# A change to a kernel

A Trainium2 kernel in raw Bass. Each change is traced through the code before it is run; then its result is given, and at the end why.

## The inputs

From the reference program:

~~~python
kernel_name = 'mk_adj_preln_d2_adj_r2_a414c7'
~~~

The reference program's inputs, by name, type and shape:

~~~text
x: float32 [32, 256, 384]
adj: float32 [32, 256, 256]
L0_gnn_W_left: float32 [2, 384, 384]
L0_gnn_W_right: float32 [2, 384, 384]
L0_gnn_W_lin: float32 [2, 384, 384]
L0_gnn_b_lin: float32 [2, 384]
L0_gnn_ln_a: float32 [2, 384]
L0_gnn_ln_b: float32 [2, 384]
L1_gnn_Wq: float32 [384, 384]
L1_gnn_Wk: float32 [384, 384]
L1_gnn_Wv: float32 [384, 384]
L1_gnn_bv: float32 [384]
L1_gnn_Wo: float32 [384, 384]
L1_gnn_bo: float32 [384]
~~~

## The kernel

This version passes the check below. Parts that the changes do not touch are left out, as marked.

~~~python
from contextlib import ExitStack
import concourse.bass as bass
from concourse import mybir
F32 = mybir.dt.float32
F32R = mybir.dt.float32r
ALU = mybir.AluOpType
ACT = mybir.ActivationFunctionType
AX = mybir.AxisListType
P = 128
GRAPHS, NODES, H = 32, 256, 384
LAYERS, HEADS = 2, 12
D = H // HEADS
KC = H // P
NB = NODES // P
HPC = P // D
PAIRS = HEADS * NB // 2
PPC = PAIRS // KC
EPS_PRE = 1e-5
EPS_STD = 1e-3
EPS_SUM = 1e-10
BIG = 3.4e38
TILE = {"T": 0, "G": NB, "H": NB + KC, "U": 2 * NB + KC, "X": 3 * NB + KC}
LAYER_TILES = 4 * NB + KC
SPLITS = NB + KC
PROJ = {("CT", 0): 0, ("CT", 1): 1, ("QK", 0): 2, ("QK", 1): 3, ("V", 0): 4, ("V", 1): 5, ("QK", 2): 6}
PROJ_SPLIT = {("CT", 0): 0, ("CT", 1): 1, ("QK", 0): 2, ("QK", 1): 3, ("QK", 2): 4}
OUT = {("O", 0): 0, ("O", 1): 1, ("O", 2): 2, ("Y", 0): 3, ("Y", 1): 4}
GNN_W = ["left0", "right0", "lin0", "left1", "right1", "lin1"]
WEIGHTS = GNN_W + ["q", "k", "v", "o"]
FIRST_WEIGHTS = 2
PROB_BUFS = 3
VECTORS = 8
SPREAD_DMAS = P // D
TENSOR_ORDER = (
    (2, "H", 1, 0), (3, "P", 1), (3, "P", 2), (2, "H", 1, 1), (3, "S", 6), (3, "P", 3), (2, "U", 1, 0),
    (2, "U", 1, 1), (3, "S", 7), (3, "O", 0), (3, "P", 4), (3, "P", 5), (3, "S", 8), (3, "S", 9), (2, "X", 1, 0),
    (2, "X", 1, 1), (1, "G", 0, 0), (3, "P", 6), (1, "G", 0, 1), (1, "G", 0, 2), (3, "P", 7), (1, "H", 0, 0),
    (1, "H", 0, 1), (1, "U", 0, 0), (2, "CT", 0), (2, "CT", 1), (1, "U", 0, 1), (3, "S", 10), (2, "QK", 0),
    (3, "O", 1), (3, "S", 11), (3, "P", 8), (1, "X", 0, 0), (1, "X", 0, 1), (3, "P", 9), (2, "QK", 1), (3, "P", 10),
    (3, "P", 11), (1, "T", 1, 0), (2, "V", 0), (3, "O", 2), (2, "S", 0), (2, "S", 1), (2, "V", 1), (1, "T", 1, 1),
    (3, "Y", 0), (3, "Y", 1), (0, "T", 0, 0), (2, "S", 2), (2, "P", 0), (1, "G", 1, 0), (2, "S", 3), (1, "G", 1, 1),
    (1, "G", 1, 2), (2, "S", 4), (0, "T", 0, 1), (2, "S", 5), (2, "QK", 2),
)
SCALAR_ORDER = (
    (3, "SC", 3), (3, "QK", 2), (3, "EX", 4), (3, "P", 1), (3, "P", 2), (3, "EX", 5), (3, "P", 3), (3, "SC", 4),
    (3, "SC", 5), (2, "E", 1, 0), (1, "T", 0, 0), (2, "E", 1, 1), (1, "T", 0, 1), (3, "EX", 6), (3, "P", 4),
    (3, "P", 5), (3, "EX", 7), (3, "SC", 6), (1, "G", 0, 0), (3, "EX", 8), (3, "O", 0), (3, "SC", 7), (3, "EX", 9),
    (1, "G", 0, 1), (3, "P", 6), (3, "P", 7), (1, "G", 0, 2), (2, "CT", 0), (2, "CT", 1), (1, "E", 0, 0),
    (3, "SC", 8), (1, "E", 0, 1), (2, "QK", 0), (3, "EX", 10), (3, "O", 1), (3, "P", 8), (3, "SC", 9),
    (3, "EX", 11), (3, "SC", 10), (3, "P", 9), (3, "SC", 11), (3, "P", 10), (3, "P", 11), (1, "T", 1, 0),
    (2, "QK", 1), (3, "O", 2), (2, "EX", 0), (1, "T", 1, 1), (2, "SC", 0), (2, "EX", 1), (2, "EX", 2),
    (1, "G", 1, 0), (2, "P", 0), (2, "EX", 3), (1, "G", 1, 1), (2, "SC", 1), (1, "G", 1, 2), (2, "SC", 2),
)
VECTOR_ORDER = (
    (3, "R", 3), (3, "S", 5), (3, "A", 4), (2, "G", 1, 2), (3, "A", 5), (3, "QK", 2), (0, "LNXa"), (3, "R", 4),
    (2, "H", 1, 0), (2, "H", 1, 1), (3, "S", 6), (3, "R", 5), (3, "A", 6), (2, "U", 1, 0), (2, "U", 1, 1),
    (3, "S", 7), (1, "T", 0, 0), (3, "A", 7), (3, "R", 6), (3, "S", 8), (1, "T", 0, 1), (2, "X", 1, 0), (3, "R", 7),
    (3, "S", 9), (2, "X", 1, 1), (2, "N", 1, 0), (1, "G", 0, 0), (2, "N", 1, 1), (1, "G", 0, 1), (2, "CLa"),
    (3, "O", 0), (1, "G", 0, 2), (2, "CNORM"), (1, "H", 0, 0), (1, "H", 0, 1), (1, "U", 0, 0), (2, "CT", 0),
    (2, "CT", 1), (3, "A", 8), (3, "R", 8), (1, "U", 0, 1), (3, "S", 10), (3, "A", 9), (3, "A", 10), (3, "R", 9),
    (2, "QK", 0), (3, "S", 11), (3, "A", 11), (3, "R", 10), (1, "X", 0, 0), (3, "R", 11), (1, "X", 0, 1),
    (1, "N", 0, 0), (1, "N", 0, 1), (1, "T", 1, 0), (2, "QK", 1), (2, "S", 0), (3, "O", 1), (3, "O", 2),
    (0, "LNXb"), (2, "S", 1), (2, "A", 0), (3, "Y", 0), (2, "R", 0), (2, "V", 0), (1, "T", 1, 1), (2, "A", 1),
    (2, "V", 1), (2, "R", 1), (2, "S", 2), (2, "A", 2), (2, "S", 3), (1, "G", 1, 0), (3, "Y", 1), (1, "G", 1, 1),
    (2, "A", 3), (2, "R", 2), (2, "S", 4),
)
GPSIMD_ORDER = (
    (2, "E", 1, 0), (2, "E", 1, 1), (3, "ACC"), (2, "X", 1, 0), (2, "X", 1, 1), (1, "MASK"), (2, "CLp"),
    (0, "LNXp"), (1, "E", 0, 0), (1, "E", 0, 1), (1, "X", 0, 0), (1, "X", 0, 1),
)
SYNC_ORDER = (
    (0, "ldx"), (3, "stack", 2), (4, "store"), (2, "ldres"), (1, "ldat"), (2, "stack", 0), (2, "ldac"), (0, "ldan"),
    (2, "stack", 1),
)
BANK = {
    ("G", 0, 0): 0, ("QK", 0): 0, ("S", 0): 0, ("T", 0, 0): 0, ("T", 1, 0): 0, ("G", 0, 2): 1, ("G", 1, 2): 1,
    ("O", 1): 1, ("P", 2): 1, ("S", 2): 1, ("S", 3): 1, ("U", 1, 1): 1, ("X", 1, 0): 1, ("Y", 0): 1, ("G", 1, 0): 2,
    ("O", 0): 2, ("S", 6): 2, ("U", 0, 1): 2, ("V", 0): 2, ("X", 0, 0): 2, ("CT", 1): 3, ("G", 0, 1): 3,
    ("P", 1): 3, ("P", 3): 3, ("P", 5): 3, ("QK", 1): 3, ("S", 11): 3, ("S", 4): 3, ("T", 1, 1): 3, ("H", 0, 0): 4,
    ("H", 1, 0): 4, ("O", 2): 4, ("P", 10): 4, ("S", 7): 4, ("S", 9): 4, ("Y", 1): 4, ("CT", 0): 5, ("G", 1, 1): 5,
    ("H", 1, 1): 5, ("P", 11): 5, ("P", 4): 5, ("P", 7): 5, ("S", 10): 5, ("S", 5): 5, ("X", 1, 1): 5, ("P", 6): 6,
    ("P", 8): 6, ("P", 9): 6, ("QK", 2): 6, ("S", 8): 6, ("U", 0, 0): 6, ("U", 1, 0): 6, ("V", 1): 6,
    ("H", 0, 1): 7, ("P", 0): 7, ("S", 1): 7, ("T", 0, 1): 7, ("X", 0, 1): 7,
}
BEHIND = max(s[0] for order in (TENSOR_ORDER, SCALAR_ORDER, VECTOR_ORDER, GPSIMD_ORDER, SYNC_ORDER) for s in order)
def steps_of(order, n):
    for behind, *step in order:
        g = n - behind
        if not isinstance(g, int) or 0 <= g < GRAPHS:
            yield g, tuple(step)
def tenant_before(n, at):
    bank = BANK[TENSOR_ORDER[at][1:]]
    for _ in range(2 * len(TENSOR_ORDER)):
        at -= 1
        if at < 0:
            at, n = len(TENSOR_ORDER) - 1, n - 1
        behind, *step = TENSOR_ORDER[at]
        g = n - behind
        if BANK[tuple(step)] == bank and (not isinstance(g, int) or 0 <= g < GRAPHS):
            return g, tuple(step)
    return None
def build(nc, x, adj, adj_t, w, vec, out):
    ctx = ExitStack()
    with ctx:
        def sb(name, shape, dt=F32):
            return ctx.enter_context(nc.sbuf_tensor(name, shape, dt))
        passed = ctx.enter_context(nc.semaphore("passed"))
        class Count:
            def __init__(self, name, per, unit=1):
                self.sem = ctx.enter_context(nc.semaphore(name))
                self.per, self.unit = per, unit
            def at(self, g, k):
                return g * (self.per * self.unit) + k * self.unit
            def due(self, g, k):
                value = self.at(g, k)
                return not isinstance(value, int) or value > 0
# ... lines 117 to 125 left out
        x_in = sb("x_in", [P, NB, H])
        adj_n = sb("adj_n", [P, NB, NODES])
        adj_tr = sb("adj_tr", [P, NB, NODES])
# ... lines 129 to 136 left out
        x1 = sb("x1", [P, NB, H])
# ... lines 138 to 146 left out
        adj_c = sb("adj_c", [P, NB, NODES])
# ... lines 148 to 152 left out
        acc = sb("acc", [P, NB, H])
# ... lines 154 to 168 left out
        banks = [ctx.enter_context(nc.psum_tensor(f"ps_bank{i}", [P, 512], F32)) for i in range(8)]
        vec_loaded = ctx.enter_context(nc.semaphore("vec_loaded"))
        pieces = [(k, c) for k in WEIGHTS for c in range(KC)]
        stages = [prob_t[:, :, :, :].rearrange("p a b c -> p (a b c)")[:, i * H:(i + 1) * H] for i in range(5)]
        piece_loaded = [ctx.enter_context(nc.semaphore(f"piece_loaded{i}")) for i in range(len(stages))]
        piece_hi = ctx.enter_context(nc.semaphore("piece_hi"))
        piece_lo = ctx.enter_context(nc.semaphore("piece_lo"))
        consts = ctx.enter_context(nc.semaphore("consts"))
        x_loaded = Count("x_loaded", 1, 16)
        xres_loaded = Count("xres_loaded", 1, 16)
        adjn_loaded = Count("adjn_loaded", 1, 16)
        adjt_loaded = Count("adjt_loaded", 1, 16)
        adjc_loaded = Count("adjc_loaded", 1, 16)
        out_stored = Count("out_stored", 1, 16)
# ... lines 183 to 185 left out
        def by_layer(name, per):
            return [Count(f"{name}{l}", per) for l in range(LAYERS)]
        mask_ready = Count("mask_ready", 1)
        gnn_full = by_layer("gnn_full", LAYER_TILES)
# ... lines 190 to 193 left out
        att_ready = by_layer("att_ready", NB)
# ... lines 195 to 200 left out
        h_next = by_layer("h_next", NB)
        c_chain = Count("c_chain", 5)
        c_rstd_ready = Count("c_rstd_ready", 1)
        c_normed = Count("c_normed", NB)
        acc_ready = Count("acc_ready", NB)
        proj_full = Count("proj_full", len(PROJ))
        proj_free = Count("proj_free", len(PROJ))
        out_full = Count("out_full", len(OUT))
        out_free = Count("out_free", len(OUT))
        proj_hi = Count("proj_hi", len(PROJ_SPLIT))
        spread = [Count("spread0", 2 * SPREAD_DMAS, 16), Count("spread1", SPREAD_DMAS, 16)]
        score_full = Count("score_full", PAIRS)
        score_free = Count("score_free", PAIRS)
        any_ready = Count("any_ready", PAIRS)
        exp_ready = Count("exp_ready", PAIRS)
        inv_ready = Count("inv_ready", PAIRS)
        scale_ready = Count("scale_ready", PAIRS)
        prob_ready = Count("prob_ready", PAIRS)
        pT_full = Count("pT_full", PAIRS)
        pT_free = Count("pT_free", PAIRS)
        out_hi = Count("out_hi", KC)
        def tile_index(kind, i):
            return TILE[kind] + i
        def node_cols(s):
            return slice((NB - 1 - s) * P, (NB - s) * P)
        def layer_before(g, l):
            return (g, 0) if l else (g - 1, 1)
        block = ctx.enter_context(nc.Block())
        @block.sync
        def _(sp):
            def load_piece(i):
                if i >= len(stages):
                    sp.wait_ge(piece_lo, i - len(stages) + 1)
                k, c = pieces[i]
                sp.dma_start(stages[i % len(stages)], w[WEIGHTS.index(k), c * P:(c + 1) * P, :])\
                    .then_inc(piece_loaded[i % len(stages)], 16)
            def load_x(g):
                l0_tiles = tile_index("T", NB)
                if gnn_full[0].due(g - 1, l0_tiles):
                    sp.wait_ge(gnn_full[0].sem, gnn_full[0].at(g - 1, l0_tiles))
                    sp.sem_inc(passed, 1)
                sp.dma_start(x_in[:, :, :], x[g].rearrange("(s p) h -> p s h", p=P)).then_inc(x_loaded.sem, 16)
            def load_adj_n(g):
                if mask_ready.due(g, 0):
                    sp.wait_ge(mask_ready.sem, mask_ready.at(g, 0))
                    sp.sem_inc(passed, 1)
                sp.dma_start(adj_n[:, :, :], adj[g].rearrange("(s p) j -> p s j", p=P)).then_inc(adjn_loaded.sem, 16)
            def load_adj_tr(g):
                if att_ready[1].due(g, 0):
                    sp.wait_ge(att_ready[1].sem, att_ready[1].at(g, 0))
                    sp.sem_inc(passed, 1)
                sp.dma_start(adj_tr[:, :, :], adj_t[g].rearrange("s p j -> p s j")).then_inc(adjt_loaded.sem, 16)
            def load_adj_c(g):
                if score_free.due(g, 0):
                    sp.wait_ge(score_free.sem, score_free.at(g, 0))
                    sp.sem_inc(passed, 1)
                sp.dma_start(adj_c[:, :, :], adj[g].rearrange("(s p) j -> p s j", p=P))\
                    .then_inc(adjc_loaded.sem, 16)
            def load_residual(g):
                if acc_ready.due(g, 0):
                    sp.wait_ge(acc_ready.sem, acc_ready.at(g, 0))
                    sp.sem_inc(passed, 1)
                    sp.wait_ge(c_normed.sem, c_normed.at(g, 0))
                    sp.sem_inc(passed, 1)
                sp.dma_start(x1[:, :, :], x[g].rearrange("(s p) h -> p s h", p=P)).then_inc(xres_loaded.sem, 16)
            def stack_parts(g, c):
                sp.wait_ge(proj_free.sem, proj_free.at(g, PROJ["QK", c] + 1))
                sp.sem_inc(passed, 1)
                h, pairs = ((g - 1, PAIRS), (g - 1, 2 * PPC), (g, PPC))[c]
                if score_full.due(h, pairs):
                    sp.wait_ge(score_full.sem, score_full.at(h, pairs))
                    sp.sem_inc(passed, 1)
                for d in range(P // D):
                    q_part, k_part = d % 2, 2 + d // 2
                    sp.dma_start(qk_stack[d * D:(d + 1) * D, c % 2, :, :, :].bitcast(F32),
                                 qk_parts[:, q_part:k_part + 1:k_part - q_part, :].bitcast(F32))\
                        .then_inc(spread[c % 2].sem, 16)
            def store_out(g):
                sp.wait_ge(out_free.sem, out_free.at(g, len(OUT)))
                sp.sem_inc(passed, 1)
                sp.dma_start(out[g].rearrange("(s p) h -> p s h", p=P), acc[:, :, :]).then_inc(out_stored.sem, 16)
            early = {("ldx",), ("ldan",), ("ldat",), ("ldres",)}
            def iteration(n):
                for g, step in steps_of(SYNC_ORDER, n):
                    kind = step[0]
                    if isinstance(g, int) and (g == 0 and step in early or g == 1 and kind == "ldx"):
                        continue
                    if kind == "ldx":
                        load_x(g)
                    elif kind == "ldan":
                        load_adj_n(g)
                    elif kind == "ldat":
                        load_adj_tr(g)
                    elif kind == "ldres":
                        load_residual(g)
                    elif kind == "ldac":
                        load_adj_c(g)
                    elif kind == "stack":
                        stack_parts(g, step[1])
                    elif kind == "store":
                        store_out(g)
            load_x(0)
            for i in range(3 * KC):
                load_piece(i)
            for i, t in enumerate([b_lin[0], b_lin[1], ln_a[0], ln_a[1], ln_b[0], ln_b[1], b_v, b_o]):
                sp.dma_start(t[:, :], vec[i:i + 1, :].to_broadcast([P, H])).then_inc(vec_loaded, 16)
            load_adj_n(0)
            load_adj_tr(0)
            load_residual(0)
            load_x(1)
            for i in range(3 * KC, len(pieces)):
                load_piece(i)
            for n in range(BEHIND + 1):
                iteration(n)
            with sp.Fori(BEHIND + 1, GRAPHS) as n:
                iteration(n)
            for n in range(GRAPHS, GRAPHS + BEHIND):
                iteration(n)
            sp.wait_ge(out_stored.sem, out_stored.at(GRAPHS, 0))
            sp.sem_inc(passed, 1)
        @block.gpsimd
        def _(pool):
            def build_masks(g):
                pool.wait_ge(adjn_loaded.sem, adjn_loaded.at(g, 1))
                pool.sem_inc(passed, 1)
                pool.wait_ge(adjt_loaded.sem, adjt_loaded.at(g, 1))
                pool.sem_inc(passed, 1)
                last_u = tile_index("U", NB)
                if gnn_free[1].due(g - 1, last_u):
                    pool.wait_ge(gnn_free[1].sem, gnn_free[1].at(g - 1, last_u))
                    pool.sem_inc(passed, 1)
                for b in range(NB):
                    pool.affine_select(out=mask[:, b, 0:P], in_=adj_tr[:, b, 0:P], compare_op=ALU.is_ge, fill=0.0,
                                       base=0, pattern=[[-1, P]], channel_multiplier=1)
                    src = adj_n[:, 0, P:2 * P] if b == 0 else adj_tr[:, 1, P:2 * P]
                    pool.tensor_scalar(mask[:, b, P:2 * P], src, 1.0, 0.0, ALU.mult, ALU.add)
                    last = pool.affine_select(out=mask[:, b, 2 * P:3 * P], in_=adj_n[:, b, b * P:(b + 1) * P],
                                              compare_op=ALU.is_ge, fill=0.0, base=-1, pattern=[[1, P]],
                                              channel_multiplier=-1)
                last.then_inc(mask_ready.sem, 1)
            def iteration(n):
                for g, step in steps_of(GPSIMD_ORDER, n):
                    kind = step[0]
                    if kind == "LNXp":
                        pool.wait_ge(x_chain.sem, x_chain.at(g, 5))
                        pool.tensor_tensor(x_rstd[:, :], x_var[:, :], power[:, 1, :], ALU.pow)\
                            .then_inc(x_rstd_ready.sem, 1)
                    elif kind == "CLp":
                        pool.wait_ge(c_chain.sem, c_chain.at(g, 5))
                        pool.tensor_tensor(c_rstd[:, :], c_var[:, :], power[:, 1, :], ALU.pow)\
                            .then_inc(c_rstd_ready.sem, 1)
                    elif kind == "ACC":
                        if isinstance(g, int) and g == 0:
                            pool.wait_ge(vec_loaded, 16 * VECTORS)
                        if out_stored.due(g, 0):
                            pool.wait_ge(out_stored.sem, out_stored.at(g, 0))
                        pool.wait_ge(h_next[1].sem, h_next[1].at(g, NB))
                        for s in range(NB):
                            pool.tensor_tensor(acc[:, s, :], x1[:, s, :], b_o[:, :], ALU.add)\
                                .then_inc(acc_ready.sem, 1)
                    elif kind == "MASK":
                        build_masks(g)
                    elif kind == "E":
                        _, l, j = step
                        pool.wait_ge(u_exp[l].sem, u_exp[l].at(g, j + 1))
                        pool.tensor_tensor(att[:, j, 0:NODES], att[:, j, 0:NODES], adj_tr[:, j, :], ALU.mult)\
                            .then_inc(att_ready[l].sem, 1)
                    elif kind == "X":
                        _, l, s = step
                        pool.wait_ge(z_stats[l].sem, z_stats[l].at(g, 2 * s + 2))
                        pool.tensor_tensor(std[:, s:s + 1], mean_var[:, s, 1:2], power[:, 0, 0:1], ALU.pow)\
                            .then_inc(z_std[l].sem, 1)
            pool.memset(power[:, 0, :], 0.5).then_inc(consts, 1)
            pool.memset(power[:, 1, :], -0.5).then_inc(consts, 1)
            pool.memset(h_lin[:, :, H:H + 2], 1.0).then_inc(consts, 1)
            pool.memset(ident[:, :], 0.0).then_inc(consts, 1)
            pool.wait_ge(consts, 4)
            pool.affine_select(out=ident[:, :], in_=ident[:, :], compare_op=ALU.not_equal, fill=1.0, base=0,
                               pattern=[[-1, P]], channel_multiplier=1).then_inc(consts, 1)
            for n in range(BEHIND + 1):
                iteration(n)
            with pool.Fori(BEHIND + 1, GRAPHS) as n:
                iteration(n)
            for n in range(GRAPHS, GRAPHS + BEHIND):
                iteration(n)
        @block.scalar
        def _(act):
            def split_piece(i):
                k, c = pieces[i]
                act.wait_ge(piece_loaded[i % len(stages)], 16 * (i // len(stages) + 1))
                act.activation(w_hi[k][:, c, :], stages[i % len(stages)], ACT.Copy).then_inc(piece_hi, 1)
            def iteration(n):
                for g, step in steps_of(SCALAR_ORDER, n):
                    kind = step[0]
                    if kind == "T":
                        _, l, s = step
                        h, m = layer_before(g, l)
                        last_u = tile_index("U", NB)
                        if gnn_full[m].due(h, last_u):
                            act.wait_ge(gnn_full[m].sem, gnn_full[m].at(h, last_u))
                        act.wait_ge(gnn_full[l].sem, gnn_full[l].at(g, tile_index("T", s) + 1))
                        tile = banks[BANK[step]]
                        act.activation(hT_hi[:, :, node_cols(s)], tile[:, 0:H].rearrange("p (c m) -> p c m", c=KC),
                                       ACT.Relu).then_inc(gnn_hi[l].sem, 1)
                    elif kind == "G":
                        _, l, c = step
                        act.wait_ge(gnn_full[l].sem, gnn_full[l].at(g, tile_index("G", c) + 1))
                        act.activation(g_hi[:, c, :], banks[BANK[step]][:, :], ACT.Copy).then_inc(gnn_hi[l].sem, 1)
                    elif kind == "E":
                        _, l, j = step
                        act.wait_ge(u_masked[l].sem, u_masked[l].at(g, j + 1))
                        act.activation(att[:, j, 0:NODES], att[:, j, 0:NODES], ACT.Exp, scale=float(H) ** -0.5)\
                            .then_inc(u_exp[l].sem, 1)
                    elif kind == "CT":
                        s = step[1]
                        if proj_full.due(g, 0):
                            act.wait_ge(proj_full.sem, proj_full.at(g, 0))
                        act.wait_ge(proj_full.sem, proj_full.at(g, PROJ[step] + 1))
                        act.activation(cT_hi[:, :, s * P:(s + 1) * P],
                                       banks[BANK[step]][:, 0:H].rearrange("p (c m) -> p c m", c=KC), ACT.Relu)\
                            .then_inc(proj_hi.sem, 1)
                    elif kind == "QK":
                        c = step[1]
                        h, half, copies = ((g - 1, 0, 2), (g, 0, 1), (g, 1, 1))[c]
                        if spread[half].due(h, SPREAD_DMAS * copies):
                            act.wait_ge(spread[half].sem, spread[half].at(h, SPREAD_DMAS * copies))
                        act.wait_ge(proj_full.sem, proj_full.at(g, PROJ[step] + 1))
                        tile = banks[BANK[step]]
                        act.activation(qk_parts[:, 0, :], tile[:, 0:NODES], ACT.Copy, scale=0.5 * float(H) ** -0.5)
                        act.activation(qk_parts[:, 2, :], tile[:, NODES:2 * NODES], ACT.Copy).then_inc(proj_hi.sem, 1)
                    elif kind == "EX":
                        k = step[1]
                        if pT_full.due(g, k + 1 - PROB_BUFS):
                            act.wait_ge(pT_full.sem, pT_full.at(g, k + 1 - PROB_BUFS))
                        act.wait_ge(score_free.sem, score_free.at(g, k + 1))
                        for i in range(2):
                            col = 2 * k + i
# ... lines 438 to 441 left out
                    elif kind == "SC":
                        k = step[1]
                        act.wait_ge(scale_ready.sem, scale_ready.at(g, k + 1))
                        for i in range(2):
                            col = 2 * k + i
# ... lines 447 to 449 left out
                    elif kind == "P":
# ... lines 451 to 453 left out
                        if k % PPC == 0 and out_full.due(h, done):
                            act.wait_ge(out_full.sem, out_full.at(h, done))
                        act.wait_ge(pT_full.sem, pT_full.at(g, k + 1))
                        act.activation(prob_t[:, :, 2 * pr:2 * pr + 2, qb * P:(qb + 1) * P],
                                       banks[BANK[step]][:, :].rearrange("p (a b m) -> p a b m", a=NB, b=2), ACT.Copy)\
                            .then_inc(pT_free.sem, 1)
                    elif kind == "O":
                        c = step[1]
                        if c == 0 and out_full.due(g, 0):
                            act.wait_ge(out_full.sem, out_full.at(g, 0))
                        act.wait_ge(out_full.sem, out_full.at(g, OUT[step] + 1))
                        act.activation(oT_hi[:, c, :], banks[BANK[step]][:, 0:NODES], ACT.Copy)\
                            .then_inc(out_hi.sem, 1)
# ... lines 467 to 475 left out
        def _(dve):
            def split_piece(i):
                k, c = pieces[i]
                dve.wait_ge(piece_hi, i + 1)
                dve.tensor_tensor(w_lo[k][:, c, :], stages[i % len(stages)], w_hi[k][:, c, :].bitcast(F32),
                                  ALU.subtract).then_inc(piece_lo, 1)
            def split_later_piece(i):
                k, c = pieces[i]
                dve.wait_ge(piece_loaded[i % len(stages)], 16 * (i // len(stages) + 1))
                dve.tensor_copy(w_hi[k][:, c, :], stages[i % len(stages)]).then_inc(piece_hi, 1)
                split_piece(i)
            def pre_norm_stats(g, src, st, mv, var, chain):
                for s in range(NB):
                    dve.bn_stats(st[:, s, :], src[:, s, :]).then_inc(chain.sem, 1)
                for s in range(NB):
                    dve.wait_ge(chain.sem, chain.at(g, s + 1))
                    dve.sem_inc(passed, 1)
                    dve.bn_aggr(mv[:, s, :], st[:, s, :]).then_inc(chain.sem, 1)
                dve.wait_ge(chain.sem, chain.at(g, 4))
                dve.tensor_scalar(var[:, :], mv[:, :, 1:2].rearrange("p s o -> p (s o)"), EPS_PRE, None, ALU.add)\
                    .then_inc(chain.sem, 1)
            def lo_relu(dst, tile, hi, cols, free):
                dve.scalar_tensor_tensor(out=dst[:, :, cols], in0=tile[:, 0:H].rearrange("p (c m) -> p c m", c=KC),
                                         scalar=0.0, in1=hi[:, :, cols].bitcast(F32),
                                         op0=ALU.max, op1=ALU.subtract).then_inc(free.sem, 1)
            def gnn_norm_stats(g, l, s):
                tile = banks[BANK["X", l, s]]
                dve.wait_ge(gnn_full[l].sem, gnn_full[l].at(g, tile_index("X", s) + 1))
                dve.bn_stats(stats[:, s, :], tile[:, 0:H]).then_inc(z_stats[l].sem, 1)
                dve.tensor_scalar(eps_sum[:, s:s + 1], tile[:, H:H + 1], EPS_SUM, EPS_STD, ALU.add, ALU.mult)\
# ... lines 506 to 513 left out
            def gnn_norm_finish(g, l, s):
# ... lines 515 to 520 left out
                dve.wait_ge(z_inv[l].sem, z_inv[l].at(g, s + 1))
                dve.wait_ge(gnn_free[l].sem, gnn_free[l].at(g, tile_index("X", s) + 1))
                fin = dve.scalar_tensor_tensor(out=z[:, s, :], in0=z[:, s, :], scalar=rstd[:, s:s + 1],
                                               in1=ln_b[l][:, :], op0=ALU.mult, op1=ALU.add)
                if l < LAYERS - 1:
                    fin.then_inc(h_next[l].sem, 1)
                else:
                    fin.then_inc(z_part.sem, 1)
                    dve.wait_ge(z_part.sem, z_part.at(g, s + 1))
                    dve.wait_ge(xres_loaded.sem, xres_loaded.at(g, 1))
                    dve.scalar_tensor_tensor(out=x1[:, s, :], in0=z[:, s, :], scalar=0.0, in1=x1[:, s, :],
                                             op0=ALU.max, op1=ALU.add).then_inc(h_next[l].sem, 1)
            def iteration(n):
                for g, step in steps_of(VECTOR_ORDER, n):
# ... lines 535 to 537 left out
                    if kind == "LNXa":
                        dve.wait_ge(x_loaded.sem, x_loaded.at(g, 1))
                        pre_norm_stats(g, x_in, x_stats, x_mv, x_var, x_chain)
                    elif kind == "LNXb":
# ... lines 542 to 548 left out
                    elif kind == "CNORM":
                        if proj_full.due(g - 1, PROJ["CT", NB - 1] + 1):
                            dve.wait_ge(proj_full.sem, proj_full.at(g - 1, PROJ["CT", NB - 1] + 1))
                        dve.wait_ge(c_rstd_ready.sem, c_rstd_ready.at(g, 1))
                        for s in range(NB):
                            dve.tensor_scalar(c_norm[:, s, :], x1[:, s, :], c_mv[:, s, 0:1], c_rstd[:, s:s + 1],
                                              ALU.subtract, ALU.mult).then_inc(c_normed.sem, 1)
                    elif kind == "T":
                        _, l, s = step
# ... lines 558 to 564 left out
                    elif kind == "H":
                        _, l, s = step
                        h, m = layer_before(g, l)
                        if s == 0 and gnn_full[m].due(h, LAYER_TILES):
                            dve.wait_ge(gnn_full[m].sem, gnn_full[m].at(h, LAYER_TILES))
                        if isinstance(g, int) and g == 0:
                            dve.wait_ge(vec_loaded, 16 * VECTORS)
                        dve.wait_ge(gnn_full[l].sem, gnn_full[l].at(g, tile_index("H", s) + 1))
                        dve.tensor_tensor(h_lin[:, s, 0:H], banks[BANK[step]][:, 0:H], b_lin[l][:, :], ALU.add)\
                            .then_inc(gnn_free[l].sem, 1)
                    elif kind == "U":
                        _, l, j = step
                        t = tile_index("U", j)
                        dve.wait_ge(mask_ready.sem, mask_ready.at(g, 1))
                        dve.wait_ge(gnn_full[l].sem, gnn_full[l].at(g, t + 1))
                        dve.tensor_tensor(att[:, j, :], banks[BANK[step]][:, 0:3 * P], mask[:, j, :], ALU.mult)\
                            .then_inc(gnn_free[l].sem, 1)
# ... lines 582 to 600 left out
                    elif kind == "V":
                        s = step[1]
                        if s == 0 and out_full.due(g - 1, OUT["O", KC - 1] + 1):
                            dve.wait_ge(out_full.sem, out_full.at(g - 1, OUT["O", KC - 1] + 1))
                        dve.wait_ge(proj_full.sem, proj_full.at(g, PROJ[step] + 1))
                        dve.tensor_tensor(v[:, s, :], banks[BANK[step]][:, 0:H], b_v[:, :], ALU.add)\
                            .then_inc(proj_free.sem, 1)
                    elif kind == "S":
                        k = step[1]
                        qb = k % PPC // 2
                        if k == 0:
                            dve.wait_ge(adjc_loaded.sem, adjc_loaded.at(g, 1))
                            dve.sem_inc(passed, 1)
                        if exp_ready.due(g, k - 1):
# ... lines 615 to 621 left out
                        for i in range(2):
                            col = 2 * k + i
                            ins = dve.tensor_tensor_reduce(neg_t[:, k % 2, i, :],
                                                           banks[BANK[step]][:, i * NODES:(i + 1) * NODES],
                                                           adj_c[:, qb, :], -2.0, BIG, ALU.add, ALU.min,
                                                           neg_max[:, col:col + 1])
                        ins.then_inc(score_free.sem, 1)
                    elif kind == "A":
                        k = step[1]
                        dve.wait_ge(score_free.sem, score_free.at(g, k + 1))
                        dve.tensor_reduce(any_t[:, 2 * k:2 * k + 2], neg_t[:, k % 2, :, :], AX.X, ALU.max,
                                          apply_absolute_value=True).then_inc(any_ready.sem, 1)
# ... lines 634 to 643 left out
                    elif kind == "O":
                        c = step[1]
                        dve.wait_ge(out_hi.sem, out_hi.at(g, c + 1))
                        dve.tensor_tensor(oT_lo[:, c, :], banks[BANK[step]][:, 0:NODES], oT_hi[:, c, :].bitcast(F32),
                                          ALU.subtract).then_inc(out_free.sem, 1)
                    elif kind == "Y":
                        s = step[1]
                        dve.wait_ge(acc_ready.sem, acc_ready.at(g, NB))
                        dve.wait_ge(out_full.sem, out_full.at(g, OUT[step] + 1))
                        dve.tensor_tensor(acc[:, s, :], banks[BANK[step]][:, 0:H], acc[:, s, :], ALU.add)\
                            .then_inc(out_free.sem, 1)
            dve.wait_ge(consts, 5)
            later_pieces = list(range(FIRST_WEIGHTS * KC, len(pieces)))
# ... lines 657 to 668 left out
        def _(pe):
            def product(dst, stationary, moving, chunks=KC):
                terms = [(c, a, b) for c in range(chunks) for a, b in ((0, 0), (0, 1), (1, 0))]
                for i, (c, a, b) in enumerate(terms):
                    ins = pe.matmul(dst, stationary(a, c), moving(b, c), start=i == 0, stop=i == len(terms) - 1)
                return ins
            hT, cT, gT, oT = (hT_hi, hT_lo), (cT_hi, cT_lo), (g_hi, g_lo), (oT_hi, oT_lo)
            wt = (w_hi, w_lo)
            def wait_for_bank(n, at):
# ... lines 678 to 682 left out
                if kind in TILE:
                    pe.wait_ge(gnn_free[step[1]].sem, gnn_free[step[1]].at(g, tile_index(kind, step[2]) + 1))
                elif step in PROJ:
                    pe.wait_ge(proj_free.sem, proj_free.at(g, PROJ[step] + 1))
                elif step in OUT:
                    pe.wait_ge(out_free.sem, out_free.at(g, OUT[step] + 1))
                elif kind == "S":
                    pe.wait_ge(score_free.sem, score_free.at(g, step[1] + 1))
                elif kind == "P":
                    pe.wait_ge(pT_free.sem, pT_free.at(g, step[1] + 1))
            def iteration(n):
                for at, (behind, *step) in enumerate(TENSOR_ORDER):
# ... lines 695 to 701 left out
                    if kind == "T":
# ... lines 703 to 708 left out
                        for c in range(KC):
                            ins = pe.transpose(tile[:, c * P:(c + 1) * P], src[:, s, c * P:(c + 1) * P], ident[:, :])
                        ins.then_inc(gnn_full[l].sem, 1)
                    elif kind == "G":
                        _, l, c = step
                        if c == 0:
                            if first:
                                pe.wait_ge(piece_lo, KC * (3 * l + 2))
                            pe.wait_ge(gnn_free[l].sem, gnn_free[l].at(g, tile_index("T", NB)))
                        for i, side in enumerate(("left", "right")):
                            ins = product(tile[:, i * NODES:(i + 1) * NODES],
                                          lambda a, k: wt[a][f"{side}{l}"][:, k, c * P:(c + 1) * P],
                                          lambda b, k: hT[b][:, k, :])
                        ins.then_inc(gnn_full[l].sem, 1)
                    elif kind == "H":
                        _, l, s = step
                        if first and s == 0:
                            pe.wait_ge(piece_lo, KC * (3 * l + 3))
                        product(tile[:, 0:H], lambda a, k: hT[a][:, k, node_cols(s)],
                                lambda b, k: wt[b][f"lin{l}"][:, k, :]).then_inc(gnn_full[l].sem, 1)
                    elif kind == "U":
                        _, l, j = step
                        if j == 0:
                            pe.wait_ge(gnn_free[l].sem, gnn_free[l].at(g, tile_index("G", KC)))
                        lead = P if j == 0 else 0
                        product(tile[:, 0:3 * P], lambda a, k: hT[a][:, k, node_cols(j)],
                                lambda b, k: gT[b][:, k, lead:lead + 3 * P]).then_inc(gnn_full[l].sem, 1)
                    elif kind == "X":
                        _, l, s = step
                        if s == 0:
                            pe.wait_ge(gnn_free[l].sem, gnn_free[l].at(g, tile_index("H", NB)))
                            pe.wait_ge(att_ready[l].sem, att_ready[l].at(g, NB))
                        for j in range(NB):
                            col = (s if j == 0 else 1 - s) * P
                            ins = pe.matmul(tile[:, 0:H + 1], att[:, j, col:col + P], h_lin[:, j, 0:H + 1],
                                            start=j == 0, stop=j == NB - 1)
                        ins.then_inc(gnn_full[l].sem, 1)
                    elif kind == "CT":
                        s = step[1]
                        pe.wait_ge(c_normed.sem, c_normed.at(g, s + 1))
                        for c in range(KC):
                            ins = pe.transpose(tile[:, c * P:(c + 1) * P], c_norm[:, s, c * P:(c + 1) * P],
                                               ident[:, :])
                        ins.then_inc(proj_full.sem, 1)
                    elif kind == "QK":
                        c = step[1]
                        if c == 0:
                            if first:
                                pe.wait_ge(piece_lo, len(pieces))
                            pe.wait_ge(proj_free.sem, proj_free.at(g, PROJ["CT", NB - 1] + 1))
                        for i, key in enumerate(("q", "k")):
                            ins = product(tile[:, i * NODES:(i + 1) * NODES],
# ... lines 761 to 799 left out
                    elif kind == "Y":
                        s = step[1]
                        pe.wait_ge(out_free.sem, out_free.at(g, KC))
                        product(tile[:, 0:H], lambda a, k: oT[a][:, k, s * P:(s + 1) * P],
                                lambda b, k: wt[b]["o"][:, k, :]).then_inc(out_full.sem, 1)
# ... lines 805 to 811 left out
def kernel(**inputs):
# ... lines 813 to 816 left out
    adj = a["adj"]
    blocks = adj.transpose(0, 2, 1).reshape(GRAPHS, NB, P, NB, P)
    adj_t = np.stack([blocks[:, 0], blocks[:, 1, :, ::-1]], axis=1).reshape(GRAPHS, NB, P, NODES)
# ... lines 820 to 834 left out
    args = [nc.dram_tensor(k, t.shape, mybir.dt.from_np(t.dtype), kind="ExternalInput").ap() for k, t in arrays.items()]
    args.append(nc.dram_tensor("out", (GRAPHS, NODES, H), F32, kind="ExternalOutput").ap())
# ... lines 837 to 839 left out
~~~

## The check

Each version is built for the chip and then run in the instruction-level simulator with its race detector on. The run must end, and the outputs must be finite and agree with the reference within bounds. A version can fail by a data race, a semaphore race, a deadlock, NaN or inf, wrong values, a read of memory that it has not written, or a refusal by the build. The simulator fills memory that was never written with NaN and refuses most reads of bytes that still belong to an earlier tile.

## Change 1, to the kernel above

~~~diff
--- before.py
+++ after.py
@@ -42,14 +42,15 @@
     (1, "G", 1, 2), (2, "S", 4), (0, "T", 0, 1), (2, "S", 5), (2, "QK", 2),
 )
 SCALAR_ORDER = (
-    (3, "SC", 3), (3, "QK", 2), (3, "EX", 4), (3, "P", 1), (3, "P", 2), (3, "EX", 5), (3, "P", 3), (3, "SC", 4),
-    (3, "SC", 5), (2, "E", 1, 0), (1, "T", 0, 0), (2, "E", 1, 1), (1, "T", 0, 1), (3, "EX", 6), (3, "P", 4),
-    (3, "P", 5), (3, "EX", 7), (3, "SC", 6), (1, "G", 0, 0), (3, "EX", 8), (3, "O", 0), (3, "SC", 7), (3, "EX", 9),
-    (1, "G", 0, 1), (3, "P", 6), (3, "P", 7), (1, "G", 0, 2), (2, "CT", 0), (2, "CT", 1), (1, "E", 0, 0),
-    (3, "SC", 8), (1, "E", 0, 1), (2, "QK", 0), (3, "EX", 10), (3, "O", 1), (3, "P", 8), (3, "SC", 9),
-    (3, "EX", 11), (3, "SC", 10), (3, "P", 9), (3, "SC", 11), (3, "P", 10), (3, "P", 11), (1, "T", 1, 0),
-    (2, "QK", 1), (3, "O", 2), (2, "EX", 0), (1, "T", 1, 1), (2, "SC", 0), (2, "EX", 1), (2, "EX", 2),
-    (1, "G", 1, 0), (2, "P", 0), (2, "EX", 3), (1, "G", 1, 1), (2, "SC", 1), (1, "G", 1, 2), (2, "SC", 2),
+    (3, "SC", 3), (3, "QK", 2), (3, "EX", 4), (0, "ldx"), (3, "P", 1), (3, "P", 2), (3, "EX", 5), (3, "P", 3),
+    (3, "SC", 4), (3, "SC", 5), (4, "store"), (2, "E", 1, 0), (1, "T", 0, 0), (2, "E", 1, 1), (1, "T", 0, 1),
+    (3, "EX", 6), (3, "P", 4), (3, "P", 5), (1, "ldat"), (3, "EX", 7), (3, "SC", 6), (1, "G", 0, 0), (3, "EX", 8),
+    (3, "O", 0), (3, "SC", 7), (3, "EX", 9), (2, "ldres"), (1, "G", 0, 1), (3, "P", 6), (3, "P", 7), (1, "G", 0, 2),
+    (2, "CT", 0), (2, "CT", 1), (1, "E", 0, 0), (3, "SC", 8), (1, "E", 0, 1), (0, "ldan"), (2, "QK", 0),
+    (3, "EX", 10), (3, "O", 1), (3, "P", 8), (3, "SC", 9), (3, "EX", 11), (2, "ldac"), (3, "SC", 10), (3, "P", 9),
+    (3, "SC", 11), (3, "P", 10), (3, "P", 11), (1, "T", 1, 0), (2, "QK", 1), (3, "O", 2), (2, "EX", 0),
+    (1, "T", 1, 1), (2, "SC", 0), (2, "EX", 1), (2, "EX", 2), (1, "G", 1, 0), (2, "P", 0), (2, "EX", 3),
+    (1, "G", 1, 1), (2, "SC", 1), (1, "G", 1, 2), (2, "SC", 2),
 )
 VECTOR_ORDER = (
     (3, "R", 3), (3, "S", 5), (3, "A", 4), (2, "G", 1, 2), (3, "A", 5), (3, "QK", 2), (0, "LNXa"), (3, "R", 4),
@@ -69,8 +70,7 @@
     (0, "LNXp"), (1, "E", 0, 0), (1, "E", 0, 1), (1, "X", 0, 0), (1, "X", 0, 1),
 )
 SYNC_ORDER = (
-    (0, "ldx"), (3, "stack", 2), (4, "store"), (2, "ldres"), (1, "ldat"), (2, "stack", 0), (2, "ldac"), (0, "ldan"),
-    (2, "stack", 1),
+    (3, "stack", 2), (2, "stack", 0), (2, "stack", 1),
 )
 BANK = {
     ("G", 0, 0): 0, ("QK", 0): 0, ("S", 0): 0, ("T", 0, 0): 0, ("T", 1, 0): 0, ("G", 0, 2): 1, ("G", 1, 2): 1,
@@ -225,6 +225,42 @@
             return slice((NB - 1 - s) * P, (NB - s) * P)
         def layer_before(g, l):
             return (g, 0) if l else (g - 1, 1)
+        def load_x(queue, g):
+            l0_tiles = tile_index("T", NB)
+            if gnn_full[0].due(g - 1, l0_tiles):
+                queue.wait_ge(gnn_full[0].sem, gnn_full[0].at(g - 1, l0_tiles))
+                queue.sem_inc(passed, 1)
+            queue.dma_start(x_in[:, :, :], x[g].rearrange("(s p) h -> p s h", p=P)).then_inc(x_loaded.sem, 16)
+        def load_adj_n(queue, g):
+            if mask_ready.due(g, 0):
+                queue.wait_ge(mask_ready.sem, mask_ready.at(g, 0))
+                queue.sem_inc(passed, 1)
+            queue.dma_start(adj_n[:, :, :], adj[g].rearrange("(s p) j -> p s j", p=P)).then_inc(adjn_loaded.sem, 16)
+        def load_adj_tr(queue, g):
+            if att_ready[1].due(g, 0):
+                queue.wait_ge(att_ready[1].sem, att_ready[1].at(g, 0))
+                queue.sem_inc(passed, 1)
+            queue.dma_start(adj_tr[:, :, :], adj_t[g].rearrange("s p j -> p s j")).then_inc(adjt_loaded.sem, 16)
+        def load_adj_c(queue, g):
+            if score_free.due(g, 0):
+                queue.wait_ge(score_free.sem, score_free.at(g, 0))
+                queue.sem_inc(passed, 1)
+            queue.dma_start(adj_c[:, :, :], adj[g].rearrange("(s p) j -> p s j", p=P))\
+                .then_inc(adjc_loaded.sem, 16)
+        def load_residual(queue, g):
+            if acc_ready.due(g, 0):
+                queue.wait_ge(acc_ready.sem, acc_ready.at(g, 0))
+                queue.sem_inc(passed, 1)
+                queue.wait_ge(c_normed.sem, c_normed.at(g, 0))
+                queue.sem_inc(passed, 1)
+            queue.dma_start(x1[:, :, :], x[g].rearrange("(s p) h -> p s h", p=P)).then_inc(xres_loaded.sem, 16)
+        def store_out(queue, g):
+            queue.wait_ge(out_free.sem, out_free.at(g, len(OUT)))
+            queue.sem_inc(passed, 1)
+            queue.dma_start(out[g].rearrange("(s p) h -> p s h", p=P), acc[:, :, :]).then_inc(out_stored.sem, 16)
+        LOADS = {"ldx": load_x, "ldan": load_adj_n, "ldat": load_adj_tr, "ldres": load_residual,
+                 "ldac": load_adj_c, "store": store_out}
+        FIRST_LOADED = {"ldx": 2, "ldan": 1, "ldat": 1, "ldres": 1, "ldac": 0, "store": 0}
         block = ctx.enter_context(nc.Block())
         @block.sync
         def _(sp):
@@ -234,35 +270,6 @@
                 k, c = pieces[i]
                 sp.dma_start(stages[i % len(stages)], w[WEIGHTS.index(k), c * P:(c + 1) * P, :])\
                     .then_inc(piece_loaded[i % len(stages)], 16)
-            def load_x(g):
-                l0_tiles = tile_index("T", NB)
-                if gnn_full[0].due(g - 1, l0_tiles):
-                    sp.wait_ge(gnn_full[0].sem, gnn_full[0].at(g - 1, l0_tiles))
-                    sp.sem_inc(passed, 1)
-                sp.dma_start(x_in[:, :, :], x[g].rearrange("(s p) h -> p s h", p=P)).then_inc(x_loaded.sem, 16)
-            def load_adj_n(g):
-                if mask_ready.due(g, 0):
-                    sp.wait_ge(mask_ready.sem, mask_ready.at(g, 0))
-                    sp.sem_inc(passed, 1)
-                sp.dma_start(adj_n[:, :, :], adj[g].rearrange("(s p) j -> p s j", p=P)).then_inc(adjn_loaded.sem, 16)
-            def load_adj_tr(g):
-                if att_ready[1].due(g, 0):
-                    sp.wait_ge(att_ready[1].sem, att_ready[1].at(g, 0))
-                    sp.sem_inc(passed, 1)
-                sp.dma_start(adj_tr[:, :, :], adj_t[g].rearrange("s p j -> p s j")).then_inc(adjt_loaded.sem, 16)
-            def load_adj_c(g):
-                if score_free.due(g, 0):
-                    sp.wait_ge(score_free.sem, score_free.at(g, 0))
-                    sp.sem_inc(passed, 1)
-                sp.dma_start(adj_c[:, :, :], adj[g].rearrange("(s p) j -> p s j", p=P))\
-                    .then_inc(adjc_loaded.sem, 16)
-            def load_residual(g):
-                if acc_ready.due(g, 0):
-                    sp.wait_ge(acc_ready.sem, acc_ready.at(g, 0))
-                    sp.sem_inc(passed, 1)
-                    sp.wait_ge(c_normed.sem, c_normed.at(g, 0))
-                    sp.sem_inc(passed, 1)
-                sp.dma_start(x1[:, :, :], x[g].rearrange("(s p) h -> p s h", p=P)).then_inc(xres_loaded.sem, 16)
             def stack_parts(g, c):
                 sp.wait_ge(proj_free.sem, proj_free.at(g, PROJ["QK", c] + 1))
                 sp.sem_inc(passed, 1)
@@ -275,39 +282,18 @@
                     sp.dma_start(qk_stack[d * D:(d + 1) * D, c % 2, :, :, :].bitcast(F32),
                                  qk_parts[:, q_part:k_part + 1:k_part - q_part, :].bitcast(F32))\
                         .then_inc(spread[c % 2].sem, 16)
-            def store_out(g):
-                sp.wait_ge(out_free.sem, out_free.at(g, len(OUT)))
-                sp.sem_inc(passed, 1)
-                sp.dma_start(out[g].rearrange("(s p) h -> p s h", p=P), acc[:, :, :]).then_inc(out_stored.sem, 16)
-            early = {("ldx",), ("ldan",), ("ldat",), ("ldres",)}
             def iteration(n):
                 for g, step in steps_of(SYNC_ORDER, n):
-                    kind = step[0]
-                    if isinstance(g, int) and (g == 0 and step in early or g == 1 and kind == "ldx"):
-                        continue
-                    if kind == "ldx":
-                        load_x(g)
-                    elif kind == "ldan":
-                        load_adj_n(g)
-                    elif kind == "ldat":
-                        load_adj_tr(g)
-                    elif kind == "ldres":
-                        load_residual(g)
-                    elif kind == "ldac":
-                        load_adj_c(g)
-                    elif kind == "stack":
-                        stack_parts(g, step[1])
-                    elif kind == "store":
-                        store_out(g)
-            load_x(0)
+                    stack_parts(g, step[1])
+            load_x(sp, 0)
             for i in range(3 * KC):
                 load_piece(i)
             for i, t in enumerate([b_lin[0], b_lin[1], ln_a[0], ln_a[1], ln_b[0], ln_b[1], b_v, b_o]):
                 sp.dma_start(t[:, :], vec[i:i + 1, :].to_broadcast([P, H])).then_inc(vec_loaded, 16)
-            load_adj_n(0)
-            load_adj_tr(0)
-            load_residual(0)
-            load_x(1)
+            load_adj_n(sp, 0)
+            load_adj_tr(sp, 0)
+            load_residual(sp, 0)
+            load_x(sp, 1)
             for i in range(3 * KC, len(pieces)):
                 load_piece(i)
             for n in range(BEHIND + 1):
@@ -392,7 +378,10 @@
             def iteration(n):
                 for g, step in steps_of(SCALAR_ORDER, n):
                     kind = step[0]
-                    if kind == "T":
+                    if kind in LOADS:
+                        if not isinstance(g, int) or g >= FIRST_LOADED[kind]:
+                            LOADS[kind](act, g)
+                    elif kind == "T":
                         _, l, s = step
                         h, m = layer_before(g, l)
                         last_u = tile_index("U", NB)
~~~

### Trace

1. Hunks in order.
 - `SCALAR_ORDER` gains `(0,"ldx")`, `(4,"store")`, `(1,"ldat")`, `(2,"ldres")`, `(0,"ldan")` and `(2,"ldac")`; the relative order of its old steps stays.
 - `SYNC_ORDER` keeps only the three `stack` steps.
 - The six load/store functions move up into `build` and take a `queue`. They touch `x_in`, `adj_n`, `adj_tr`, `adj_c`, `x1`, `acc`, and the semaphores `x_loaded`, `adjn_loaded`, `adjt_loaded`, `adjc_loaded`, `xres_loaded`, `out_stored`, `passed`.
 - `LOADS` and `FIRST_LOADED` are new.
 - The SP block loses those functions and calls the prologue loads with `sp`.
 - The ACT `iteration` dispatches `kind in LOADS`. No PSUM bank or shape changes.

2. Are the same transfers issued, each once? The old code skipped g=0 for ldx, ldan, ldat and ldres, and g=1 for ldx. `FIRST_LOADED` is 2, 1, 1, 1 and 0, 0 for ldac and store, so the skipped set is identical. `BEHIND` is a max over all orders; `(4,"store")` now sits in `SCALAR_ORDER`, so it stays 4. The loops are n=0..4, `Fori(5, 32)`, then n=32..35. Graph 0 is stored at n=4 and graph 31 at n=35. SP's last wait is `out_stored.at(32, 0)` = 512 = 32 stores × 16. The counts agree.

3. Are the operands legal? The Trainium skill's DMA page says DMAs issued from ACT are HWDGE, as from SP. All six are plain fp32 copies with no cast or transpose, SBUF on one side, 128 partitions on the slow dimension, so k is 16 and the 65,535-descriptor limit is far off. The `g` passed on ACT comes from ACT's own loop variable. The closures name buffers and counters created before `block`.

4. Can two queues now increment one semaphore without order? `x_loaded`: SP issues g=0 and 1, ACT issues g=2 at n=2 after `gnn_full[0].at(1, 2)`. That needs graph 1's T tiles, hence its normalisation, which waits `x_loaded.at(1, 1)` = 32 in LNXa. `adjn_loaded`: ACT's g=1 waits `mask_ready.at(1, 0)` = 1, raised after the pool waited for 16. `adjt_loaded`: g=1 waits `att_ready[1].at(1, 0)` = 2, behind graph 0's masks, which waited for 16. `xres_loaded`: g=1 waits `acc_ready` 2; ACC waits `h_next[1]` 2, raised after `xres_loaded` 16. Each handover is ordered. `adjc_loaded` and `out_stored` have one issuer. Nothing printed waits on `passed`.

5. Do the overwrites stay protected? Each function carries the same `wait_ge` lines as before, on cross-engine semaphores, so the protection does not depend on the old issuer. At n=2, `ldac` for g=0 has `due(0, 0)` false and waits for nothing, but it is the first write of `adj_c`. It may now run beside SP's remaining weight pieces; those land in `prob_t` slices through `stages`, a different buffer. The ACT lines for EX and SC are partly left out; the waits protecting `adj_c` are unchanged.

6. Deadlock is the main question, because ACT now stops at each load's wait. Take steady n. `ldx` waits graph n-1's T tiles, made by PE in `(0,"T",0,1)` of iteration n-1. ACT's preceding `(3,"QK",2)` waits PE's last step of n-1, later than that T. The wait adds nothing. In the prologue, n=2 waits PE's iteration-1 T, and the ACT steps that PE needs before it lie in ACT's iteration 1, already issued.

7. Does LNXa get its data in time? DVE reaches LNXa after R3, S5, A4, G, A5 and QK 2. ACT reaches ldx after SC 3, QK 2 and EX 4. EX 4 needs `pT_full.at(g, 2)`, PE's P 1, behind H 1 0, whose bank 4 was last held by Y 1 and freed by DVE in n-1. SC 3 needs R 3, before LNXa. No printed ACT wait before ldx needs DVE past LNXa.

8. `store` waits `out_free.at(n-4, 5)`, all five for each graph through n-4... correction: `at(g, 5)` with g=n-4 covers graph n-4 itself, whose last Y is DVE `(3,"Y",1)` in n-1. EX 4 already needed S 4, after that Y. The pool's ACC of graph n-3 waits this store; the pool precedes ACC with E 1 0 and E 1 1, which need ACT's E after the store. Nothing on ACT up to those E steps needs ACC: SC 4 and SC 5 need R 4 and R 5, behind PE H 1 and DVE S 6. That line stays open to progress.

9. `ldat` (g=n-1) waits `att_ready[1].at(n-1, 0)`, whose last contribution is the pool's `(2,"E",1,1)` of graph n-2. Its input `u_exp` comes from ACT's own `(2,"E",1,1)`, which stands before `ldat`. Had they been the other way round this would hang. The MASK of graph n-1 comes later on the pool and receives its data.

10. `ldres` (g=n-2) stands after EX 9. It waits ACC of graph n-3, which needs the store (earlier on ACT) and `h_next[1]` from DVE in n-1, plus CNORM of n-3 in n-1. DVE `(2,"N",1,0)` stalls until this load. Does ACT need DVE beyond N first? SC 7 needs R 7; EX 8 and EX 9 need S 8 and S 9; all precede N. EX 9 also needs `pT_full.at(g, 7)`, PE's P 6, after X 1 0, X 1 1 and G 0 0. X 1 0 takes bank 1 from U 1 1 (DVE, earlier); X 1 1 takes bank 5 from P 4 (ACT, earlier); G 0 0 needs the T copies, at DVE `(1,"T",0,1)`, earlier; P 6 takes bank 6 from S 8. ACT's O 0 needs only PE's O 0, before P 4. So ACT passes EX 9 while DVE is still at or before N, and no cycle forms.

11. `ldan` waits masks through graph n-1. ACT's preceding `(1,"E",0,0)` needs `u_masked`, from DVE's U, which waits `mask_ready.at(n-1, 1)` = n, the same value. `ldac` waits `score_free.at(n-2, 0)` = 12(n-2); EX 11 just before waits `at(n-3, 12)`, the same number. Both are already met. DVE `(2,"S",0)` comes after and its load is issued.

12. SP now holds only stacks after the prologue, so they wait on fewer things. `(2,"stack",0)` waits PE's S 11 of graph n-3, ahead of PE's QK 0. The prologue still orders x(0), nine pieces, vectors, adj, residual, x(1), remaining pieces, as before. Epilogue n=32: `ldat` g=31 waits E of graph 30, earlier on ACT; fine.

13. The gaps in `iteration`, `wait_for_bank` and `gnn_norm_finish` hide some waits; the diff does not alter them. Riskiest is `ldres` inside ACT's stream, since DVE waits for it; it is closed by EX 9's needs (`score_free` 10, `pT_full` 7), all produced before DVE's N. Next is `ldat`, closed by ACT's E 1 1 standing ahead. No fault was found, so the forecast is that it passes.

Verdict before the run: it passes the check (chance of passing: 90 in 100).

### Result

The version passed the check. It also gave the right result on a Trainium2 chip.

## Why change 1 passed

A near version deadlocked:

~~~text
DeadlockException: Deadlock detected!
simulate(): machine quiescent with 12 timeline(s) still parked — deadlock:
  Core 0: DVE waits for ACT, ACT waits for DVE.
  The program has branches, so an instruction said to be still to come may never run.
  Core 0: DVE is stuck at I-2042 (BNStats, kernel.py:478): x_loaded (Sem110) is 32 and must be >= 48. ACT I-631 (DMACopy, kernel.py:233) would add 16, but comes 7 instructions after I-620, where ACT is stuck; 3 more instructions would add to it.
[cut]
~~~

From that version to this one:

~~~diff
--- before.py
+++ after.py
@@ -43,12 +43,12 @@
 )
 SCALAR_ORDER = (
-    (3, "SC", 3), (3, "QK", 2), (3, "EX", 4), (3, "P", 1), (3, "P", 2), (3, "EX", 5), (3, "P", 3), (3, "SC", 4),
-    (3, "SC", 5), (2, "E", 1, 0), (1, "T", 0, 0), (2, "E", 1, 1), (1, "T", 0, 1), (0, "ldx"), (3, "EX", 6),
-    (3, "P", 4), (3, "P", 5), (3, "EX", 7), (3, "SC", 6), (1, "G", 0, 0), (3, "EX", 8), (3, "O", 0), (3, "SC", 7),
-    (3, "EX", 9), (1, "G", 0, 1), (3, "P", 6), (3, "P", 7), (1, "G", 0, 2), (2, "CT", 0), (2, "CT", 1),
-    (1, "E", 0, 0), (3, "SC", 8), (1, "ldat"), (1, "E", 0, 1), (0, "ldan"), (2, "QK", 0), (3, "EX", 10),
-    (3, "O", 1), (3, "P", 8), (3, "SC", 9), (3, "EX", 11), (2, "ldac"), (3, "SC", 10), (3, "P", 9), (3, "SC", 11),
-    (3, "P", 10), (3, "P", 11), (1, "T", 1, 0), (2, "QK", 1), (3, "O", 2), (2, "EX", 0), (1, "T", 1, 1),
-    (4, "store"), (2, "SC", 0), (2, "EX", 1), (2, "EX", 2), (1, "G", 1, 0), (2, "P", 0), (2, "ldres"), (2, "EX", 3),
+    (3, "SC", 3), (3, "QK", 2), (3, "EX", 4), (0, "ldx"), (3, "P", 1), (3, "P", 2), (3, "EX", 5), (3, "P", 3),
+    (3, "SC", 4), (3, "SC", 5), (4, "store"), (2, "E", 1, 0), (1, "T", 0, 0), (2, "E", 1, 1), (1, "T", 0, 1),
+    (3, "EX", 6), (3, "P", 4), (3, "P", 5), (1, "ldat"), (3, "EX", 7), (3, "SC", 6), (1, "G", 0, 0), (3, "EX", 8),
+    (3, "O", 0), (3, "SC", 7), (3, "EX", 9), (2, "ldres"), (1, "G", 0, 1), (3, "P", 6), (3, "P", 7), (1, "G", 0, 2),
+    (2, "CT", 0), (2, "CT", 1), (1, "E", 0, 0), (3, "SC", 8), (1, "E", 0, 1), (0, "ldan"), (2, "QK", 0),
+    (3, "EX", 10), (3, "O", 1), (3, "P", 8), (3, "SC", 9), (3, "EX", 11), (2, "ldac"), (3, "SC", 10), (3, "P", 9),
+    (3, "SC", 11), (3, "P", 10), (3, "P", 11), (1, "T", 1, 0), (2, "QK", 1), (3, "O", 2), (2, "EX", 0),
+    (1, "T", 1, 1), (2, "SC", 0), (2, "EX", 1), (2, "EX", 2), (1, "G", 1, 0), (2, "P", 0), (2, "EX", 3),
     (1, "G", 1, 1), (2, "SC", 1), (1, "G", 1, 2), (2, "SC", 2),
 )
~~~

The riskiest point is `(0, "ldx")` becoming part of ACT's in-order stream while DVE needs that load at `(0, "LNXa")`, before its H and U steps. In the passing order `ldx` stands before `(3, "SC", 4)` and `(2, "E", 1, 0)`, so ACT issues graph n's load before it needs anything that DVE makes after `LNXa`. `load_x` itself waits `gnn_full[0].at(g - 1, 2)`, the T tiles that PE makes in iteration n-1.

The near version puts `ldx` after `(1, "T", 0, 1)`, behind both E steps. At n=2 DVE waits for `x_loaded` 48, which is `at(2, 1)`; SP's `load_x(0)` and `load_x(1)` gave 32. ACT is stuck before its own DMACopy, likely at graph 0's `(2, "E", 1, 0)`, which waits `u_masked`. That comes with DVE's `(2, "U", 1, 0)`, after `LNXa`. Each engine waits for a later step of the other, as the message says.

Read from the orders, not run: the near version's `ldat` stands after `(1, "E", 0, 0)`, whose U waits for the mask that needs that load. Its `ldres` stands after the CT steps, which need `CNORM`, after the N step that reads `x1`. The passing order puts both loads earlier. The rule comes from the code's orders and the message.

The trace in hindsight. The forecast was right. Steps 6 and 7 decided it: the wait inside `ldx` is already met in steady state and at n=2 needs only PE's iteration 1, and nothing before it on ACT needs DVE past `LNXa`.

Step 5 is false in "It may now run beside SP's remaining weight pieces": at n=2 ACT reaches `ldac` only after its `(2, "QK", 0)`, which needs PE's QK 0 of graph 0, and that step first waits `piece_lo` for `len(pieces)`, so every piece has landed by then.

Step 12 is false in "ahead of PE's QK 0": `TENSOR_ORDER` has `(2, "QK", 0)`, `(3, "O", 1)`, `(3, "S", 11)`, so S 11 follows QK 0.

Step 8 is false for R 4 in "behind PE H 1 and DVE S 6": `(3, "R", 4)` comes directly after `LNXa`, before DVE's H steps and S 6; only R 5 is behind them.

Step 9 tested `ldat` against the E it waits for, and left out the other bound, `(2, "CT", 0)`, which needs the pool's `CLp`, behind `MASK`; the passing order also meets it.

The SC, R and z-related links in steps 7, 8 and 10 rest on left-out lines; the pass settles them for the simulator, and the chip run gave the right result.

To carry over. When a load moves into a compute engine's in-order stream, check both bounds of its place: after the work its wait needs, and before any step on that engine that needs the load's consumer or work queued behind that consumer.
